# A change to a kernel

A Trainium2 kernel in raw Bass. Each change is traced through the code before it is run; then its result is given, and at the end why.

## The inputs

From the reference program:

~~~python
kernel_name = 'mk_adaln_d2_jaxref_r8_ba14d4'
~~~

The reference program's inputs, by name, type and shape:

~~~text
L0_attn_x: float32 [32, 256, 128]
L0_attn_Wq: float32 [128, 128]
L0_attn_Wk: float32 [128, 128]
L0_attn_Wv: float32 [128, 128]
L0_attn_Wo: float32 [128, 128]
L0_attn_ln_g: float32 [128]
L0_attn_ln_b: float32 [128]
L0_attn_head_scales: float32 [8]
L0_attn_head_dirs: float32 [8, 3]
L0_ffn_gate_w: bfloat16 [32, 128]
L0_ffn_bias: float32 [32]
L0_ffn_W1: bfloat16 [32, 128, 64]
L0_ffn_W3: bfloat16 [32, 128, 64]
L0_ffn_W2: bfloat16 [32, 64, 128]
L0_ffn_sw1: bfloat16 [64, 128]
L0_ffn_sw3: bfloat16 [64, 128]
L0_ffn_sw2: bfloat16 [128, 64]
L0_c: float32 [32, 128]
L0_wmod: float32 [128, 768]
L1_attn_Wk: float32 [128, 128]
L1_attn_bk: float32 [128]
L1_attn_Wq: float32 [128, 128]
L1_attn_bq: float32 [128]
L1_attn_Wv: float32 [128, 128]
L1_attn_bv: float32 [128]
L1_attn_Wbeta: float32 [16, 128]
L1_attn_bbeta: float32 [16]
L1_attn_conv_k: float32 [128, 4]
L1_attn_conv_q: float32 [128, 4]
L1_attn_conv_v: float32 [128, 4]
L1_attn_rms_w: float32 [8]
L1_attn_Wout: float32 [128, 128]
L1_attn_bout: float32 [128]
L1_ffn_norm_scale: float32 [128]
L1_ffn_w_router: float32 [8, 128]
L1_ffn_w_up: float32 [8, 704, 128]
L1_ffn_w_down: float32 [8, 128, 352]
L1_c: float32 [32, 128]
L1_wmod: float32 [128, 768]
~~~

## The kernel

This version passes the check below. Parts that the changes do not touch are left out, as marked.

~~~python
from contextlib import ExitStack
import numpy as np
import concourse.bass as bass
from concourse import mybir
F32 = mybir.dt.float32
BF16 = mybir.dt.bfloat16
U32 = mybir.dt.uint32
ALU = mybir.AluOpType
ACT = mybir.ActivationFunctionType
AX = mybir.AxisListType
B, T, D = 32, 256, 128
N = B * T
LN_EPS = 1e-5
RMS_EPS = 1e-6
CH = 512
# ... lines 16 to 18 left out
GROUPS, PER = 2, 4
SLOT = 32
KB = T // SLOT
NEG = -1e30
SCALE0 = 1.0 / DH0 ** 0.5
GEO_D = 3
E0, I0, K0, CAP = 32, 64, 4, 2 * 512 * 4 // 32
# ... lines 26 to 30 left out
def constants():
    p = np.arange(128)
    quad, slot = p // SLOT, p % SLOT
# ... lines 34 to 38 left out
    inv = (1.0 / np.float32(10000.0) ** (np.arange(0, DH0, 2, dtype=np.float32) / np.float32(DH0))).astype(np.float32)
# ... lines 40 to 56 left out
    at = 128 * np.arange(T // 128)[None, :] + p[:, None] + 1.0
# ... lines 58 to 70 left out
    own, none = np.where(late, NEG, 0.0), np.zeros((128, T))
# ... lines 72 to 74 left out
def table_columns(tables):
    at, out = 0, {}
# ... lines 77 to 85 left out
class Scope(ExitStack):
# ... lines 87 to 89 left out
    def sb(self, name, shape, dt=F32):
        return self.enter_context(self.nc.sbuf_tensor(f"{self.name}_{name}", shape, dt))
    def ps(self, name, shape=(128, 512), dt=F32):
        return self.enter_context(self.nc.psum_tensor(f"{self.name}_{name}", list(shape), dt))
    def sems(self, names, tag=""):
        made = {n: self.nc.alloc_semaphore(f"{self.name}_{n}{tag}") for n in names.split()}
        self.taken += made.values()
        return Named(made)
# ... lines 98 to 161 left out
class Rstd:
    STEPS = 3
# ... lines 164 to 180 left out
def run_roots(nc, dve, group, psums, eps, it, made=None):
# ... lines 182 to 201 left out
        before = 3 * Rstd.STEPS * it + 3 * n
# ... lines 203 to 219 left out
def load_phase(nc, dram, g):
    SIDE = PAR * TILES
    LAST = NCH // PAR - 1
    STEPS = 3
    ROOT = 3 * STEPS
    with Scope(nc, "load") as s:
        rows = s.sb("rows", [128, 4, PAR, TILES, D])
        unit = s.sb("unit", [128, PAR, TILES, D])
# ... lines 228 to 307 left out
        def _(act):
            def modulate(i):
                for par in both:
                    act.wait_ge(k[par].by_channel, i + 1)
                    if i > 2:
                        act.wait_ge(k[par].by_token, i - 2)
                        act.wait_ge(k[par].passed, i - 2)
                    for j in range(BPC):
                        b = batch(i, par, j)
                        last = nc.scalar.activation(h[:, i % 3, par, j * T:(j + 1) * T], channel[par][:, j * T:(j + 1) * T],
                                                    ACT.Identity, scale=g.mod[:, 0, 1, bass.ds(b, 1)],
                                                    bias=g.mod[:, 0, 0, bass.ds(b, 1)])
                    last.then_inc(k[par].modulated, 1)
            def norm2(i):
                run = i + 1
                act.wait_ge(c.shift, run + 1)
                for par in both:
# ... lines 325 to 327 left out
                    for r in range(TILES):
                        j = SIDE + par * TILES + r
                        last = nc.scalar.activation(unit2[:, par, r, :], token[par][:, 128 * r:128 * r + 128], ACT.Identity,
                                                    scale=y[:, run % 2, j:j + 1], bias=shift[:, run % 2, j:j + 1])
                    last.then_inc(k[par].unit2, 1)
            def affine(i):
                for par in both:
                    act.wait_ge(k[par].by_channel2, i + 1)
                    nc.scalar.activation(g.xnT[:, cols(i, par)], channel2[par][:, :], ACT.Identity,
                                         scale=ln[:, 0:1], bias=ln[:, 1:2]).then_inc(k[par].xn, 1)
# ... lines 338 to 411 left out
        def _(pool):
            def norm(i, run, first):
                pool.wait_ge(c.shift, run + 1)
                for par in both:
                    pool.wait_ge(rows_in(i, par), 16 * (i // 4 + 1))
                    if i > 0:
                        pool.wait_ge(k[par].by_channel, i)
                    for r in range(TILES):
                        j = first + par * TILES + r
                        last = nc.gpsimd.tensor_scalar(unit[:, par, r, :], rows[:, i % 4, par, r, :], y[:, run % 2, j:j + 1],
                                                       shift[:, run % 2, j:j + 1], ALU.mult, ALU.add)
                    last.then_inc(k[par].unit, 1)
# ... lines 424 to 429 left out
BANKS = 3
ROW_OFF = [SLOT * n * (n + 1) // 2 for n in range(KB + 1)]
EARLY_OFF = [SLOT * n * (n - 1) // 2 for n in range(KB + 1)]
def attention_phase(nc, dram, g):
    with Scope(nc, "attn") as s:
# ... lines 435 to 457 left out
        PITCH = T + SLOT
        turned = s.sb("turned", [128, 2, GROUPS, KB * PITCH])
# ... lines 460 to 464 left out
        score = [s.ps(f"score{i}") for i in range(BANKS)]
# ... lines 466 to 481 left out
        def _(pe):
# ... lines 483 to 510 left out
            def scores(b, par, gr):
                pe.wait_ge(by_group[gr].q_diag, b + 1)
                pe.wait_ge(k.k_ready, b + 1)
                for bank in range(BANKS):
                    pe.wait_ge(by_bank[bank].att_exp, GROUPS * b + gr)
                    here = [n for n, (at, _, _) in KEYS_AT.items() if at == bank]
                    for n in here[1::2]:
                        _, c, size = KEYS_AT[n]
                        pair = score[bank][:, c - size:c + size].rearrange("p (n j) -> p n j", n=2)
                        nc.tensor.matmul(pair, g.t("ident_bf"), g.t("mask_pair").rearrange("p (n j) -> p n j", n=2)[:, :, T - size:T],
                                         start=n == here[1], stop=False)
                    for n in here:
                        _, c, size = KEYS_AT[n]
                        last = nc.tensor.matmul(score[bank][:, c:c + size], q_diag[:, gr, n], kk[:, par, 0:size],
                                                start=False, stop=n == here[-1])
                    last.then_inc(by_bank[bank].scored, 1)
# ... lines 527 to 559 left out
        def _(act):
            act.wait_ge(k.cleared, 2)
            def geo_exps(b, par, gr):
# ... lines 563 to 565 left out
                for n in range(1, KB):
                    nc.scalar.activation(p_geo[:, gr, EARLY_OFF[n]:EARLY_OFF[n + 1]],
                                         kp_wide[:, par, gr, 0:n, :].rearrange("p n i -> p (n i)"), ACT.Exp,
                                         scale=geo_cols[:, par, 0, n, gr:gr + 1], bias=geo_cols[:, par, 1, n, gr:gr + 1])
# ... lines 570 to 572 left out
            def att_exps(b, gr):
                act.wait_ge(by_group[gr].att_turned, b)
                for bank in range(BANKS):
                    act.wait_ge(by_bank[bank].max_read, GROUPS * b + gr + 1)
                    for n, (at, c, size) in KEYS_AT.items():
                        if at == bank:
                            last = nc.scalar.activation(p_att[:, gr, ROW_OFF[n]:ROW_OFF[n + 1]],
                                                        score[at][:, c:c + SLOT * (n + 1)], ACT.Exp, bias=mx[:, gr, n:n + 1])
                    last.then_inc(by_bank[bank].att_exp, 1)
            def front(b, par):
                act.wait_ge(k.rows_made, b + 1)
                act.wait_ge(k.geo_cols, b)
                nc.scalar.activation(geo_rows[:, :, :].rearrange("p s t -> p (s t)"), q_rows_ps[:, :], ACT.Copy)\
# ... lines 586 to 588 left out
                nc.scalar.activation(less_qp[:, :], q_rows_ps[:, 0:T], ACT.Copy, scale=-1.0).then_inc(k.less_qp, 1)
                act.wait_ge(k.kp_made, b + 1)
                nc.scalar.activation(kp_wide[:, par].rearrange("p g n i -> p (g n i)"), k_wide_ps[:, :], ACT.Copy)\
# ... lines 592 to 604 left out
        def _(dve):
            nc.vector.memset(v_diag[:, :, :, :, :], 0.0).then_inc(k.cleared, 1)
            nc.vector.memset(mx[:, :, :], 0.0).then_inc(k.cleared, 1)
            dve.wait_ge(k.cleared, 2)
            for h in range(PER):
                nc.vector.memset(v_diag[SLOT * h:SLOT * h + SLOT, :, :, h, DH0:DH0 + 1], 1.0).then_inc(k.ones, 1)
            dve.wait_ge(k.w_in, 64)
# ... lines 612 to 645 left out
            def read_max(b, gr):
                for bank in range(BANKS):
                    dve.wait_ge(by_bank[bank].scored, GROUPS * b + gr + 1)
                    for at, c, size, n in ((0, 0, 256, 6), (1, 0, 192, 4), (1, 384, 64, 0), (2, 0, 128, 2)):
                        if at == bank:
                            last = nc.vector.tensor_reduce(mx[:, gr, n:n + 2], score[at][:, c:c + 2 * size]
                                                           .rearrange("p (n j) -> p n j", n=2), AX.X, ALU.max, negate=True)
                    last.then_inc(by_bank[bank].max_read, 1)
            def by_key(kind, gr):
                return turned[:, kind, gr, 0:KB * T].rearrange("p (j q) -> p j q", q=T)
# ... lines 656 to 663 left out
            def turn_geo(b, gr):
# ... lines 665 to 669 left out
                nc.vector.transpose(turned[:, 1, gr, :].rearrange("p (n i) -> p n i", i=PITCH)[:, :, 0:SLOT], p_own[:, gr])\
# ... lines 671 to 675 left out
            def coefs(b):
# ... lines 677 to 681 left out
                nc.vector.tensor_tensor(grouped, grouped, share[:, :, :].rearrange("p g s -> p (g s)")[:, :, None]
                                        .to_broadcast([128, 2 * GROUPS, KB]), ALU.mult).then_inc(k.coef, 1)
# ... lines 684 to 723 left out
        def _(pool):
            def diagonal(out, rows, mask, size):
                return nc.gpsimd.tensor_tensor(out, rows[:, :, None, :].to_broadcast([128, KB, PER, size]),
                                               mask[:, None, :, None].to_broadcast([128, KB, PER, size]), ALU.mult)
            def combine(b):
                pool.wait_ge(k.coef, b + 1)
                nc.gpsimd.tensor_tensor(ow[:, :, :, :].rearrange("p g n d -> p (g n) d"),
                                        oT[:, :, :, 0:DH0].rearrange("p g n d -> p (g n) d"),
                                        coef[:, :, :].rearrange("p g n -> p (g n)")[:, :, None]
                                        .to_broadcast([128, 2 * GROUPS * KB, DH0]), ALU.mult).then_inc(k.weighted, 1)
# ... lines 734 to 763 left out
            def geo(b, par):
# ... lines 765 to 770 left out
                by_query = [geo_cols[:, par, n, :, 0:GROUPS].rearrange("p n g -> p g n")[:, :, :, None].to_broadcast(shape)
# ... lines 772 to 778 left out
                nc.gpsimd.tensor_tensor(geo_own[:, par], geo_own[:, par], g.t("mask_own")[:, None, None, :].to_broadcast(shape),
                                        ALU.add).then_inc(k.geo_own, 1)
            pool.wait_ge(k.ones, PER)
# ... lines 782 to 792 left out
                    spread_queries(b + 1, 1 - par)
                    geo(b + 1, 1 - par)
            combine(B - 1)
class Chain:
    def __init__(self, eng, sem, per, it):
        self.eng, self.sem, self.per, self.it, self.n = eng, sem, per, it, 0
    def __call__(self, ins, wait=True):
        ins.then_inc(self.sem, 1)
        self.n += 1
        assert self.n <= self.per
        if wait:
            self.done()
    def done(self):
        self.eng.wait_ge(self.sem, self.per * self.it + self.n)
TILES = CH // 128
ROW = D + E0
# ... lines 809 to 815 stand in the diff
        gate_w = s.sb("gate_w", [128, E0], BF16)
        gate_wf = s.sb("gate_wf", [128, E0])
        bias = s.sb("bias", [128, E0])
        iota = s.sb("iota", [128, CAP], BF16)
        before = s.sb("before", [128, 128], BF16)
        ones = s.sb("ones", [128, 128], BF16)
        zero = s.sb("zero", [128, 13 * D])
        zero_bf = s.sb("zero_bf", [128, 128], BF16)
        sq = s.sb("sq", [128, PAR * CH])
        unit = s.sb("unit", [128, PAR * CH])
        turned_var = s.sb("turned_var", [128, PAR * RC, SLOT])
        root_v = s.sb("root_v", [128, PAR * RC])
# ... lines 828 to 843 stand in the diff
        place = s.sb("place", [128, SIDE, E0])
# ... lines 845 to 851 stand in the diff
        mid = s.ps("mid", (128, PAR * CH))
# ... lines 853 to 859 stand in the diff
        MASKED = 2 * SIDE + 5
# ... lines 861 to 866 stand in the diff
        def _(sp):
            sp.dma_start(gate_w[:, :], dram["gate_w"]).then_inc(c.w_in, 16)
            sp.dma_start(bias[:, :], dram["gate_bias"].to_broadcast([128, E0])).then_inc(c.w_in, 16)
            sp.wait_ge(c.zeroed, 1)
            for n in range(2):
                acc = g.acc[n].rearrange("(p r) c -> p (r c)", p=128)
                for i in range(5):
                    sp.dma_start(acc[:, i * 13 * D:(i + 1) * 13 * D], zero[:, :]).then_inc(c.zero_out, 16)
            sp.dma_start(g.rows[N:N + CAP, :], zero[:, 0:ROW]).then_inc(c.zero_out, 16)
# ... lines 876 to 882 stand in the diff
        def _(pe):
            pe.wait_ge(c.consts, 5)
            nc.tensor.matmul(slots_ps[:, 0:3 * E0], zero_bf[:, :], zero_bf[:, 0:3 * E0], start=True, stop=False)
            def norm(i):
                pe.wait_ge(c.rows_read, i)
                for par in range(PAR):
                    last = nc.tensor.matmul(mid[:, half(par)], g.t("center"), g.xT[:, chunk(i, par)], start=True, stop=True)
                last.then_inc(c.centered, 1)
                pe.wait_ge(c.squared, i + 1)
                for par in range(PAR):
                    last = nc.tensor.matmul(var[:, half(par)], g.t("mean"), sq[:, half(par)], start=True, stop=True)
# ... lines 894 to 899 stand in the diff
                for j in range(SIDE):
                    last = nc.tensor.transpose(mid[:, 128 * j:128 * j + 128], g.xnT[:, tile(i, j)], g.t("ident"))
                last.then_inc(c.turned, 1)
            def count(i):
                pe.wait_ge(c.route, STEPS * i + MASKED)
                if i > 0:
                    pe.wait_ge(c.placed, i)
                    pe.wait_ge(c.counted, i)
                flat = mask[:, :, :].rearrange("p j e -> p (j e)")
                nc.tensor.matmul(counts[:, 0:WIDTH], before[:, :], flat, start=True, stop=False)
                for d in range(1, SIDE + 1):
                    last = nc.tensor.matmul(counts[:, d * E0:WIDTH], ones[:, :], flat[:, 0:WIDTH - d * E0],
# ... lines 912 to 933 stand in the diff
        @block.scalar
        def _(act):
            def squares(i):
                act.wait_ge(c.centered, i + 1)
                act.wait_ge(c.var, i)
                nc.scalar.activation(sq[:, :], mid[:, :], ACT.Square).then_inc(c.squared, 1)
            def modulate(i):
                act.wait_ge(c.unit, i + 1)
                for j in range(PAR * BPC):
                    b = i * (PAR * BPC) + j
                    last = nc.scalar.activation(g.xnT[:, bass.ds(b * T, T)], unit[:, j * T:(j + 1) * T], ACT.Identity,
                                                scale=g.mod[:, 0, 4, bass.ds(b, 1)], bias=g.mod[:, 0, 3, bass.ds(b, 1)])
# ... lines 946 to 982 stand in the diff
            nc.vector.memset(zero[:, :], 0.0).then_inc(c.zeroed, 1)
            nc.vector.memset(base[:, :], 0.0).then_inc(c.cleared, 1)
            nc.vector.memset(zero_bf[:, :], 0.0).then_inc(c.consts, 1)
            nc.vector.memset(mask[:, SIDE, :], 0.0).then_inc(c.consts, 1)
            nc.vector.tensor_copy(before[:, :], g.t("before")).then_inc(c.consts, 1)
            nc.vector.tensor_copy(ones[:, :], g.t("ones")).then_inc(c.consts, 1)
            nc.vector.tensor_copy(iota[:, :], g.t("iota")[:, 0:CAP]).then_inc(c.cleared, 1)
            dve.wait_ge(c.w_in, 32)
            nc.vector.tensor_copy(gate_wf[:, :], gate_w[:, :]).then_inc(c.consts, 1)
            dve.wait_ge(c.cleared, 2)
            def norm(i):
                dve.wait_ge(c.var, i + 1)
                nc.vector.transpose(turned_var[:, :, :].rearrange("p n i -> p (n i)"), var[:, :]).then_inc(c.var_turned, 1)
                dve.wait_ge(c.var_turned, i + 1)
                nc.vector.tensor_scalar(root_v[:, :], turned_var[:, :, 0], LN_EPS, None, ALU.add).then_inc(c.v, 1)
                dve.wait_ge(c.v, i + 1)
                if i > 0:
                    dve.wait_ge(c.inv, i)
                nc.vector.tensor_scalar(root_y[:, :].bitcast(mybir.dt.int32), root_v[:, :].bitcast(mybir.dt.int32),
                                        -0.5, Rstd.MAGIC, ALU.mult, ALU.add).then_inc(c.guess, 1)
                dve.wait_ge(c.guess, i + 1)
                for n in range(Rstd.STEPS):
                    done = ROOT * i + 3 * n
                    if done:
                        dve.wait_ge(c.newton, done)
                    nc.vector.scalar_tensor_tensor(root_t[:, :], root_y[:, :], -0.5, root_y[:, :], ALU.mult, ALU.mult)\
                        .then_inc(c.newton, 1)
                    dve.wait_ge(c.newton, done + 1)
                    nc.vector.tensor_tensor(root_t[:, :], root_t[:, :], root_v[:, :], ALU.mult).then_inc(c.newton, 1)
                    dve.wait_ge(c.newton, done + 2)
                    nc.vector.scalar_tensor_tensor(root_y[:, :], root_t[:, :], 1.5, root_y[:, :], ALU.add, ALU.mult)\
                        .then_inc(c.newton, 1)
                dve.wait_ge(c.newton, ROOT * (i + 1))
                if i > 0:
                    dve.wait_ge(c.unit, i)
                nc.vector.transpose(inv[:, :].rearrange("p (n i) -> p n i", i=SLOT),
                                    root_y[:, :, None].to_broadcast([128, PAR * RC, SLOT])).then_inc(c.inv, 1)
                dve.wait_ge(c.inv, i + 1)
                if i > 0:
                    dve.wait_ge(c.modulated, i)
                nc.vector.tensor_tensor(unit[:, :], mid[:, :], inv[:, :], ALU.mult).then_inc(c.unit, 1)
# ... lines 1024 to 1030 stand in the diff
                then.done()
                nc.vector.tensor_copy(seen[:, :], top[:, 0, 0:1])
                for j in range(SIDE):
# ... lines 1034 to 1056 stand in the diff
                nc.vector.tensor_tensor(place[:, :, :], counts[:, 0:SIDE * E0].rearrange("p (j e) -> p j e", e=E0),
# ... lines 1058 to 1080 stand in the diff
            dve.wait_ge(c.held, 1)
            nc.vector.tensor_scalar(free[:, :], held[:, 0, :], -1.0, 1.0, ALU.mult, ALU.add).then_inc(c.tail, 1)
            nc.vector.scalar_tensor_tensor(held[:, 1, :], held[:, 2, :], 128.0, held[:, 1, :], ALU.mult, ALU.add)\
                .then_inc(c.tail, 1)
            dve.wait_ge(c.tail, 2)
            nc.vector.scalar_tensor_tensor(held[:, 1, :], free[:, :], g.t("past"), held[:, 1, :], ALU.mult, ALU.add)\
                .then_inc(c.tail, 1)
            dve.wait_ge(c.tail, 3)
            nc.vector.tensor_copy(g.slot_token[:, :], held[:, 1, :])
# ... lines 1090 to 1102 stand in the diff
    LAST = E0 // PAR - 1
    AHEAD = 8
    with Scope(nc, "exp") as s:
        w13_bf = s.sb("w13_bf", [128, E0, 2 * I0], BF16)
        w2_bf = s.sb("w2_bf", [I0, E0, D], BF16)
        sw_bf = s.sb("sw_bf", [128, 2, I0], BF16)
        sw2_bf = s.sb("sw2_bf", [I0, D], BF16)
        w13 = s.sb("w13", [128, E0, 2 * I0])
        w2 = s.sb("w2", [I0, E0, D])
        sw = s.sb("sw", [128, 2, I0])
        sw2 = s.sb("sw2", [I0, D])
        rows = s.sb("rows", [128, E0 * ROW])
        y = s.sb("y", [128, E0 * D])
        xgT = s.sb("xgT", [128, PAR, 128])
        gate = s.sb("gate", [I0, PAR, 128])
        hid = s.sb("hid", [I0, PAR, 128])
        gate_s = s.sb("gate_s", [I0, CH])
        hid_s = s.sb("hid_s", [I0, CH])
        turned = s.ps("turned")
# ... lines 1122 to 1124 left out
        c = s.sems("w_in sw_ready w13 w2 turned x_copied up gate hid down y up_s gate_s hid_s shared x_done added0 added1")
        gathered = [s.sems("gathered", n).gathered for n in range(LAST + 1)]
# ... lines 1127 to 1129 left out
        def _(sp):
            sp.dma_start(sw_bf[:, :, :], dram["sw13"]).then_inc(c.w_in, 16)
            sp.dma_start(sw2_bf[:, :], dram["sw2"]).then_inc(c.w_in, 16)
            sp.dma_start(w13_bf[:, :, :], dram["w13"]).then_inc(c.w_in, 16)
            sp.dma_start(w2_bf[:, :, :], dram["w2"]).then_inc(c.w_in, 16)
        @block.gpsimd
        def _(pool):
            def gather(e):
                nc.gpsimd.indirect_dma_start(rows[:, e * ROW:(e + 1) * ROW], None, g.rows,
# ... lines 1139 to 1154 left out
        def _(pe):
            def turn(i):
                pe.wait_ge(gathered[i], 16 * PAR)
                pe.wait_ge(c.x_copied, i)
                for par in range(PAR):
                    e = i * PAR + par
                    last = nc.tensor.transpose(turned[:, par * 128:(par + 1) * 128], rows[:, e * ROW:e * ROW + D], g.t("ident"))
                last.then_inc(c.turned, 1)
            def make_up(i):
# ... lines 1164 to 1166 left out
                for half in range(2):
                    for par in range(PAR):
                        at = (half * PAR + par) * 128
                        last = nc.tensor.matmul(up[i % 2][0:I0, at:at + 128], w13[:, i * PAR + par, half * I0:(half + 1) * I0],
# ... lines 1171 to 1201 left out
        def _(act):
            def copy_x(i):
                act.wait_ge(c.turned, i + 1)
                act.wait_ge(c.up, i)
                nc.scalar.activation(xgT[:, :, :].rearrange("p n t -> p (n t)"), turned[:, 0:PAR * 128], ACT.Copy).then_inc(c.x_copied, 1)
# ... lines 1207 to 1215 left out
            act.wait_ge(c.w_in, 64)
            nc.scalar.activation(sw2[:, :], sw2_bf[:, :], ACT.Copy).then_inc(c.sw_ready, 1)
            nc.scalar.activation(w2[:, :, :], w2_bf[:, :, :], ACT.Copy).then_inc(c.w2, 1)
# ... lines 1219 to 1226 left out
        def _(dve):
            dve.wait_ge(c.w_in, 64)
# ... lines 1229 to 1235 left out
            def output(i):
                dve.wait_ge(c.down, i + 1)
                for par in range(PAR):
                    e = i * PAR + par
                    nc.vector.tensor_scalar(y[:, e * D:(e + 1) * D], down[i % 2][:, par * D:(par + 1) * D],
                                            rows[:, e * ROW + D + e:e * ROW + D + e + 1], None, ALU.mult).then_inc(c.y, 1)
# ... lines 1242 to 1261 left out
def project_phase(nc, dram, g):
    LEAD = CONV - 1
    HEADS = H1
    SUMS = PAR * TILES * HEADS
    STEPS = 3
    ROOT = 3 * STEPS
    SIDE = PAR * TILES
    RING = 4
    with Scope(nc, "proj") as s:
# ... lines 1271 to 1273 left out
        bias = s.sb("bias", [128, 4])
        taps = s.sb("taps", [128, 3, CONV])
        last_bias = s.sb("last_bias", [128, 3])
        rows = s.sb("rows", [128, PAR, 2, TILES, D])
# ... lines 1278 to 1283 left out
        unit = s.sb("unit", [128, PAR, TILES, D])
# ... lines 1285 to 1290 left out
        inv = s.sb("inv", [128, 2, HEADS, PAR * TILES])
# ... lines 1292 to 1296 left out
        wide = s.ps("wide")
        c = s.sems("w_in wide zeroed picks stats moments norm_v own guess newton shift length inv_made narrow narrow_out"
                   " tapped tap_added")
        k = [s.sems("rows_in summed turned x_added x_out by_token unit by_channel modulated made0 made1 made2 made3"
# ... lines 1301 to 1303 left out
        LAST = NCH // PAR - 1
# ... lines 1305 to 1307 left out
        def widened(n, par):
            return made[2 + n] if par else wide
        @block.sync
        def _(sp):
            for dst, name in ((w[:, :, :], "w1_qkv"), (wb[:, :], "w_beta"), (bias[:, :], "b1"), (taps[:, :, :], "taps")):
                sp.dma_start(dst, dram[name]).then_inc(c.w_in, 16)
            for i in range(0, NCH // PAR):
                for par in both:
                    if i > 0:
                        sp.wait_ge(k[par].turned, i)
                    for n in range(2):
                        sp.dma_start(rows[:, par, n], g.acc[n][cols(i, par), :].rearrange("(r p) c -> p r c", p=128))\
# ... lines 1320 to 1326 left out
        def _(pe):
            pe.wait_ge(c.wide, 2)
            def turn(i):
                for par in both:
                    pe.wait_ge(k[par].summed, i + 1)
                    if i > 0:
                        pe.wait_ge(k[par].modulated, i)
                    for r in range(TILES):
                        last = nc.tensor.transpose(front[par][:, 128 * r:128 * r + 128], rows[:, par, 0, r, :], g.t("ident"))
                    last.then_inc(k[par].turned, 1)
# ... lines 1337 to 1343 left out
            def channels(i):
                for par in both:
                    pe.wait_ge(k[par].unit, i + 1)
                    for r in range(TILES):
                        last = nc.tensor.transpose(front[par][:, 128 * r:128 * r + 128], unit[:, par, r, :], g.t("ident"))
# ... lines 1349 to 1438 left out
        def _(act):
            act.wait_ge(c.wide, 2)
            act.wait_ge(c.zeroed, 1)
            def norm(i):
                act.wait_ge(c.shift, i + 1)
                for par in both:
                    act.wait_ge(k[par].by_token, i + 1)
                    if i > 0:
                        act.wait_ge(k[par].by_channel, i)
                    for r in range(TILES):
                        j = par * TILES + r
                        last = nc.scalar.activation(unit[:, par, r, :], front[par][:, 128 * r:128 * r + 128], ACT.Identity,
                                                    scale=root_y[:, j:j + 1], bias=shift[:, j:j + 1])
                    last.then_inc(k[par].unit, 1)
            def modulate(i):
                for par in both:
                    act.wait_ge(k[par].by_channel, i + 1)
                    if i > 0:
                        act.wait_ge(k[par].made3, i)
                    for j in range(BPC):
                        b = i * (PAR * BPC) + par * BPC + j
                        last = nc.scalar.activation(h3[:, par, j * T:(j + 1) * T], front[par][:, j * T:(j + 1) * T],
                                                    ACT.Identity, scale=g.mod[:, 1, 1, bass.ds(b, 1)],
                                                    bias=g.mod[:, 1, 0, bass.ds(b, 1)])
                    last.then_inc(k[par].modulated, 1)
            def pads(i, n):
                for par in both:
# ... lines 1466 to 1475 left out
                    nc.scalar.activation(kept[n][:, cols(i, par)], result[:, :], ACT.Identity, scale=taps[:, n, LEAD:CONV],
                                         bias=last_bias[:, n:n + 1])\
# ... lines 1478 to 1507 left out
            def tap_values(i):
                for tap in range(LEAD):
                    for par in both:
# ... lines 1511 to 1514 left out
                        nc.scalar.activation(tapped[:, use % RING], pad[:, par, 2, :, tap:tap + T], ACT.Copy,
                                             scale=taps[:, 2, tap:tap + 1]).then_inc(c.tapped, 1)
# ... lines 1517 to 1537 left out
        def _(dve):
# ... lines 1539 to 1564 left out
            def roots(run, norm, lengths):
# ... lines 1566 to 1581 left out
                for n in range(STEPS):
                    done = ROOT * run + 3 * n
# ... lines 1584 to 1596 left out
            def convolve(i, n):
                for tap in range(LEAD):
                    for par in both:
                        done = (k[par].conv0, k[par].conv1)[n]
# ... lines 1601 to 1607 left out
            def invert(i):
                flat = inv[:, :, :, :].rearrange("p n h j -> p (n h j)")
# ... lines 1610 to 1620 left out
            def scale(i, n, par):
# ... lines 1622 to 1694 left out
def delta_phase(nc, dram, g):
# ... lines 1696 to 1704 left out
    with Scope(nc, "delta") as s:
# ... lines 1706 to 1786 left out
        def _(act):
# ... lines 1788 to 1794 left out
            def own_values(i, group, d):
# ... lines 1796 to 1799 left out
                ins = nc.scalar.activation(v_own[:, group % 2, d], by_token(g.vT, first, GT), ACT.Copy,
                                           scale=g.t("less_own")[:, d:d + 1])
                if d == DH1 - 1:
                    ins.then_inc(k.v_in, 1)
            def scale(i, t):
# ... lines 1805 to 1809 left out
                nc.scalar.activation(sW[:, t % 4, :], W[:, t % 4].rearrange("p d b -> p (d b)"), ACT.Copy,
                                     scale=g.t("step")[:, bass.ds(step, 1)]).then_inc(k.scaled, 1)
# ... lines 1812 to 1821 left out
            def body(i):
                for pp in range(8):
                    group, place = pp // 4, pp % 4
# ... lines 1825 to 1841 left out
        def _(dve):
# ... lines 1843 to 1856 left out
            def product(i, pp, h):
                pair = 8 * i + pp
# ... lines 1859 to 1865 left out
            def change(i, pp, h):
                pair = 8 * i + pp
# ... lines 1868 to 1871 left out
            def update(i, pp, h, n):
                pair = 8 * i + pp
# ... lines 1874 to 1884 left out
            def body(i):
                for pp in range(8):
                    pair = 8 * i + pp
# ... lines 1888 to 1929 left out
def mix_phase(nc, dram, g):
    I32 = mybir.dt.int32
    HEADS = H1
    SIDE = PAR * TILES
    STEPS = 3
    ROOT = 3 * STEPS
    RMS, NORM, HEAD = slice(0, SIDE), slice(SIDE, 2 * SIDE), slice(2 * SIDE, 2 * SIDE + SIDE * HEADS)
    ROUTE = 17
    MASKED = 14
    FAR = -3.0e38
    LAST = NCH // PAR - 1
    PIECES = 4
    with Scope(nc, "mix") as s:
# ... lines 1943 to 1954 left out
        on = s.sb("on", [128, PAR, CH])
        mixed = s.sb("mixed", [128, PAR, CH])
        unit = s.sb("unit", [128, PAR, TILES, D])
        h4 = s.sb("h4", [128, PAR, CH])
        rows = s.sb("rows", [128, 2, PAR, TILES, K1, ROW1])
        ids = s.sb("ids", [128, N // 128, K1], U32)
        slot = s.sb("slot", [128, N // 128 * K1], U32)
# ... lines 1962 to 1971 left out
        before = s.sb("before", [128, 128], BF16)
        ones = s.sb("ones", [128, 128], BF16)
        score = s.sb("score", [128, SIDE, E1])
# ... lines 1975 to 1979 left out
        onehot = s.sb("onehot", [128, SIDE, K1, E1])
        mask = s.sb("mask", [128, SIDE + 1, E1], BF16)
        less = s.sb("less", [128, SIDE, E1 + K1])
        ex = s.sb("ex", [128, SIDE, E1 + K1])
        total = s.sb("total", [128, SIDE])
        place = s.sb("place", [128, SIDE, E1])
        own = s.sb("own", [128, SIDE, K1, E1])
        place_of = s.sb("place_of", [128, SIDE, K1])
        base = s.sb("base", [128, E1])
        mid = [s.ps(f"mid{par}") for par in range(PAR)]
# ... lines 1990 to 1994 left out
        logits, counts = small[:, 0:SIDE * E1], small[:, SIDE * E1:(2 * SIDE + 1) * E1]
# ... lines 1996 to 2141 left out
            def norm(i):
                act.wait_ge(c.shift, i + 1)
                for par in both:
                    act.wait_ge(k[par].by_token, i + 1)
                    if i > 0:
                        act.wait_ge(k[par].by_channel, i)
                    for r in range(TILES):
                        j = par * TILES + r
                        last = nc.scalar.activation(unit[:, par, r, :], front[par][:, 128 * r:128 * r + 128], ACT.Identity,
                                                    scale=root_y[:, (i + 1) % 2, SIDE + j:SIDE + j + 1],
                                                    bias=shift[:, (i + 1) % 2, j:j + 1])
                    last.then_inc(k[par].unit, 1)
# ... lines 2154 to 2159 left out
            def modulate(i, par):
                act.wait_ge(k[par].by_channel, i + 1)
                if i > 0:
                    act.wait_ge(k[par].turned, i)
                    act.wait_ge(k[par].skipped, i)
                for j in range(BPC):
                    b = i * (PAR * BPC) + par * BPC + j
                    last = nc.scalar.activation(h4[:, par, j * T:(j + 1) * T], front[par][:, j * T:(j + 1) * T],
                                                ACT.Identity, scale=g.mod[:, 1, 4, bass.ds(b, 1)],
                                                bias=g.mod[:, 1, 3, bass.ds(b, 1)])
                last.then_inc(k[par].modulated, 1)
# ... lines 2171 to 2176 left out
            def copy_rows(i, par):
                if par == 0:
                    act.wait_ge(c.newton, ROOT * (i + 3))
                act.wait_ge(k[par].turned, i + 1)
                if i > 1:
                    for done in sent:
                        act.wait_ge(done, 16 * SIDE * K1 // 2 * (i - 1))
                for r in range(TILES):
                    j = par * TILES + r
                    last = nc.scalar.activation(rows[:, i % 2, par, r, :, 0:D],
                                                rowt[par][:, None, 128 * r:128 * r + 128].to_broadcast([128, K1, D]),
                                                ACT.Copy, scale=root_y[:, i % 2, j:j + 1])
                last.then_inc(k[par].rows_read, 1)
# ... lines 2190 to 2225 left out
            nc.vector.tensor_copy(before[:, :], g.t("before")).then_inc(c.consts, 1)
            nc.vector.tensor_copy(ones[:, :], g.t("ones")).then_inc(c.consts, 1)
            nc.vector.memset(mask[:, SIDE, :], 0.0).then_inc(c.consts, 1)
            nc.vector.tensor_scalar(from_end[:, :], g.t("iota")[:, 0:E1], -1.0, float(E1), ALU.mult, ALU.add).then_inc(c.consts, 1)
            nc.vector.tensor_scalar(base[:, :], g.t("iota")[:, 0:E1], float(CAP1), None, ALU.mult).then_inc(c.consts, 1)
# ... lines 2231 to 2366 left out
                table(nc.vector.scalar_tensor_tensor(used[:, :], g.t("iota")[:, 0:E1], -float(CAP1), base[:, :], ALU.mult, ALU.add))
# ... lines 2368 to 2370 left out
                table(nc.vector.tensor_tensor_scan(ends[:, :], g.t("ones")[:, 0:E1], used[:, :], 0.0, ALU.mult, ALU.add), wait=False)
                table(nc.vector.tensor_scalar(jump[:, :], used[:, :], -128.0, float(CAP1), ALU.mult, ALU.add))
                table(nc.vector.tensor_tensor(past[:, :, :], g.t("iota")[:, :, None].to_broadcast([128, TILES1, E1]),
                                              ends[:, None, :].to_broadcast([128, TILES1, E1]), ALU.is_ge))
# ... lines 2375 to 2378 left out
                table(nc.vector.scalar_tensor_tensor(g.tile_row[:, :], g.t("iota"), 128.0, first_row[:, :], ALU.mult, ALU.add))
# ... lines 2380 to 2405 left out
            nc.gpsimd.tensor_scalar(fill_id[:, :], g.t("iota")[:, 0:2 * E1], 128.0, g.t("row_no"), ALU.mult, ALU.add)\
# ... lines 2407 to 2573 left out
        rows = s.sb("rows", [128, PAR, K1, TILES, D])
# ... lines 2575 to 2577 left out
        done = s.sb("done", [128, PAR, TILES, D])
# ... lines 2579 to 2661 left out
    turned = lambda w: w.reshape(H0, DH0, D)[:, turn].reshape(D, D)
# ... lines 2663 to 2690 left out
def build(nc, dram, out):
# ... lines 2692 to 2694 left out
    with ExitStack() as ctx:
# ... lines 2696 to 2698 left out
        def t(name):
            if name in cols:
                return g.tab[:, cols[name][0]:cols[name][1]]
            return g.tab_bf[:, cols_bf[name][0]:cols_bf[name][1]]
        g.t = t
        g.mod = ctx.enter_context(nc.sbuf_tensor("mod", [128, 2, 6, B], F32))
# ... lines 2705 to 2707 left out
        g.rows = nc.dram_tensor("rows", (N + CAP, ROW), F32, kind="Internal").ap()
# ... lines 2709 to 2744 left out
~~~

## The check

Each version is built for the chip and then run in the instruction-level simulator with its race detector on. The run must end, and the outputs must be finite and agree with the reference within bounds. A version can fail by a data race, a semaphore race, a deadlock, NaN or inf, wrong values, a read of memory that it has not written, or a refusal by the build. The simulator fills memory that was never written with NaN and refuses most reads of bytes that still belong to an earlier tile. The race detector takes semaphore waits and drains, with what follows from them, as order. Queue order serves between TensorE's matmuls and transposes, except in the row-tile case below; on another engine it does not order a compute instruction's write after an earlier compute instruction's read, whatever the distance. It also counts as data races, when nothing orders them, two engines on one PSUM bank and 32-partition quadrant, reads included; two matmuls from different row tiles of one tiling mode into one bank and quadrant; and two Pool instructions in which different Q7 cores both read or both write the same 16 partitions, the cores being counted from each operand's start partition. A wait on an engine's compute instruction covers its earlier compute instructions. Most reads of SBUF or PSUM bytes last written under another tensor's name are refused, padding included.

## Change 1, to the kernel above

~~~diff
--- before.py
+++ after.py
@@ -809,7 +809,6 @@
 def route_phase(nc, dram, g):
     SIDE = PAR * TILES
     CHOICES = SIDE * K0
-    BY_ACT = 5 * K0
     LAST = NCH // PAR - 1
     WIDTH = (SIDE + 1) * E0
     with Scope(nc, "route") as s:
@@ -828,16 +827,15 @@
         root_y = s.sb("root_y", [128, PAR * RC])
         root_t = s.sb("root_t", [128, PAR * RC])
         inv = s.sb("inv", [128, PAR * CH])
-        rows = s.sb("rows", [128, SIDE, ROW])
-        score = s.sb("score", [128, SIDE, E0])
+        rows = s.sb("rows", [128, 2, SIDE, ROW])
+        score = s.sb("score", [128, 2, SIDE, E0])
         biased = s.sb("biased", [128, SIDE, E0])
         top = s.sb("top", [128, SIDE, 8])
         top_at = s.sb("top_at", [128, SIDE, 8], U32)
         chosen = s.sb("chosen", [128, SIDE, K0])
-        onehot = s.sb("onehot", [128, SIDE, K0, E0], BF16)
         two = s.sb("two", [128, SIDE, 2, E0], BF16)
         mask = s.sb("mask", [128, SIDE + 1, E0], BF16)
-        by_expert = s.sb("by_expert", [128, 3, CHOICES, E0], BF16)
+        by_expert = s.sb("by_expert", [128, 2, 3, CHOICES, E0], BF16)
         gates = s.sb("gates", [128, SIDE, E0])
         total = s.sb("total", [128, SIDE])
         seen = s.sb("seen", [128, 1])
@@ -845,7 +843,7 @@
         base = s.sb("base", [128, E0])
         own = s.sb("own", [128, SIDE, K0, E0])
         slot = s.sb("slot", [128, CHOICES])
-        off = s.sb("off", [128, BY_ACT, CAP], BF16)
+        off = s.sb("off", [128, CHOICES, CAP], BF16)
         by_slot = s.sb("by_slot", [128, CHOICES, CAP], BF16)
         held = s.sb("held", [128, 3, E0])
         free = s.sb("free", [128, E0])
@@ -853,7 +851,7 @@
         var = s.ps("var", (128, PAR * CH))
         logits, counts, slots_ps = s.ps("logits"), s.ps("counts"), s.ps("slots_ps")
         c = s.sems("w_in zeroed consts cleared zero_out rows_out centered squared var var_turned v guess newton inv unit modulated"
-                   " logits turned score rows_read route mask placed counted owned slot spread off by_act by_dve slots_added"
+                   " logits turned score rows_read route mask placed counted owned slot spread off by_slot slots_added"
                    " slots_done held tail")
         block = s.block()
         STEPS = 2 * SIDE + 11
@@ -861,6 +859,7 @@
         ROOT = 3 * Rstd.STEPS
         pair = lambda i: bass.ds(i * (PAR * CH), PAR * CH)
         chunk = lambda i, par: bass.ds(i * (PAR * CH) + par * CH, CH)
+        onehots = lambda i: by_expert[:, i % 2, 0].rearrange("p (j c) e -> p j c e", c=K0)
         half = lambda par: slice(par * CH, (par + 1) * CH)
         tile = lambda i, j: bass.ds(i * (PAR * CH) + 128 * j, 128)
         @block.sync
@@ -876,7 +875,7 @@
             for i in range(0, LAST + 1):
                 sp.wait_ge(c.rows_read, i + 1)
                 sp.wait_ge(c.route, STEPS * (i + 1))
-                sp.dma_start(g.rows[pair(i), :].rearrange("(r p) c -> p r c", p=128), rows[:, :, :]).then_inc(c.rows_out, 16)
+                sp.dma_start(g.rows[pair(i), :].rearrange("(r p) c -> p r c", p=128), rows[:, i % 2, :, :]).then_inc(c.rows_out, 16)
             sp.wait_ge(c.rows_out, 16 * (LAST + 1))
             sp.wait_ge(c.zero_out, 16 * 11)
         @block.tensor
@@ -894,6 +893,7 @@
                 last.then_inc(c.var, 1)
             def score_and_turn(i):
                 pe.wait_ge(c.modulated, i + 1)
+                pe.wait_ge(c.score, i)
                 for j in range(SIDE):
                     last = nc.tensor.matmul(logits[:, j * E0:(j + 1) * E0], g.xnT[:, tile(i, j)], gate_wf[:, :], start=True, stop=True)
                 last.then_inc(c.logits, 1)
@@ -912,22 +912,22 @@
                                             start=False, stop=d == SIDE)
                 last.then_inc(c.mask, 1)
             def add_slots(i):
-                pe.wait_ge(c.by_act, i + 1)
-                pe.wait_ge(c.by_dve, i + 1)
-                pe.wait_ge(c.spread, 3 * (i + 1))
+                pe.wait_ge(c.by_slot, i + 1)
+                pe.wait_ge(c.spread, 2 * (i + 1))
                 for n in range(CHOICES):
-                    last = nc.tensor.matmul(slots_ps[:, 0:3 * E0], by_slot[:, n, :], by_expert[:, :, n, :], start=False, stop=False)
+                    last = nc.tensor.matmul(slots_ps[:, 0:3 * E0], by_slot[:, n, :], by_expert[:, i % 2, :, n, :], start=False, stop=False)
                 last.then_inc(c.slots_added, 1)
-            norm(0)
-            score_and_turn(0)
+            for i in range(2):
+                norm(i)
+                score_and_turn(i)
             for i in range(0, LAST + 1):
-                if i < LAST:
-                    norm(i + 1)
+                if i + 2 <= LAST:
+                    norm(i + 2)
                 count(i)
                 if i > 0:
                     add_slots(i - 1)
-                if i < LAST:
-                    score_and_turn(i + 1)
+                if i + 2 <= LAST:
+                    score_and_turn(i + 2)
             add_slots(LAST)
             nc.tensor.matmul(slots_ps[:, 0:3 * E0], zero_bf[:, :], zero_bf[:, 0:3 * E0], start=False, stop=True)\
                 .then_inc(c.slots_done, 1)
@@ -946,37 +946,40 @@
                 last.then_inc(c.modulated, 1)
             def scores(i):
                 act.wait_ge(c.logits, i + 1)
-                act.wait_ge(c.route, STEPS * i)
-                nc.scalar.activation(score[:, :, :].rearrange("p j e -> p (j e)"), logits[:, 0:SIDE * E0], ACT.Sigmoid)\
+                if i > 1:
+                    act.wait_ge(c.route, STEPS * (i - 1))
+                nc.scalar.activation(score[:, i % 2].rearrange("p j e -> p (j e)"), logits[:, 0:SIDE * E0], ACT.Sigmoid)\
                     .then_inc(c.score, 1)
             def copy_rows(i):
                 act.wait_ge(c.turned, i + 1)
-                act.wait_ge(c.rows_out, 16 * i)
-                nc.scalar.activation(rows[:, :, 0:D], mid[:, :].rearrange("p (j c) -> p j c", c=D), ACT.Copy).then_inc(c.rows_read, 1)
+                if i > 1:
+                    act.wait_ge(c.rows_out, 16 * (i - 1))
+                nc.scalar.activation(rows[:, i % 2, :, 0:D], mid[:, :].rearrange("p (j c) -> p j c", c=D), ACT.Copy).then_inc(c.rows_read, 1)
             def spread(i):
                 act.wait_ge(c.cleared, 2)
                 act.wait_ge(c.slot, i + 1)
-                if i > 0:
-                    act.wait_ge(c.by_act, i)
-                for n in range(BY_ACT):
+                act.wait_ge(c.by_slot, i)
+                for n in range(CHOICES):
                     last = nc.scalar.activation(off[:, n, :], iota[:, :], ACT.Square, scale=-1.0, bias=slot[:, n:n + 1])
                 last.then_inc(c.off, 1)
                 act.wait_ge(c.off, i + 1)
                 act.wait_ge(c.slots_added, i)
-                nc.scalar.activation(by_slot[:, 0:BY_ACT, :], off[:, :, :], ACT.Relu, scale=-1.0, bias=g.t("ones")[:, 0:1])\
-                    .then_inc(c.by_act, 1)
-            squares(0)
-            modulate(0)
-            scores(0)
+                nc.scalar.activation(by_slot[:, :, :], off[:, :, :], ACT.Relu, scale=-1.0, bias=g.t("ones")[:, 0:1])\
+                    .then_inc(c.by_slot, 1)
+            for i in range(2):
+                squares(i)
+                modulate(i)
+                scores(i)
+                copy_rows(i)
             for i in range(0, LAST + 1):
-                copy_rows(i)
-                if i < LAST:
-                    squares(i + 1)
+                if i + 2 <= LAST:
+                    squares(i + 2)
                 if i > 0:
                     spread(i - 1)
-                if i < LAST:
-                    modulate(i + 1)
-                    scores(i + 1)
+                if i + 2 <= LAST:
+                    modulate(i + 2)
+                    scores(i + 2)
+                    copy_rows(i + 2)
             spread(LAST)
         @block.vector
         def _(dve):
@@ -1024,7 +1027,7 @@
             def choose(i):
                 then = Chain(dve, c.route, STEPS, i)
                 dve.wait_ge(c.score, i + 1)
-                then(nc.vector.tensor_tensor(biased[:, :, :], score[:, :, :], bias[:, None, :].to_broadcast([128, SIDE, E0]), ALU.add))
+                then(nc.vector.tensor_tensor(biased[:, :, :], score[:, i % 2], bias[:, None, :].to_broadcast([128, SIDE, E0]), ALU.add))
                 nc.vector.tensor_copy(seen[:, :], biased[:, 0, 0:1])
                 for j in range(SIDE):
                     then(nc.vector.max(top[:, j, :], biased[:, j, :]), wait=False)
@@ -1034,23 +1037,26 @@
                     then(nc.vector.max_index(top_at[:, j, :], top[:, j, :], biased[:, j, :]), wait=False)
                 then.done()
                 then(nc.vector.tensor_copy(chosen[:, :, :], top_at[:, :, 0:K0]))
-                dve.wait_ge(c.spread, 3 * i)
-                then(nc.vector.tensor_tensor(onehot[:, :, :, :].rearrange("p j c e -> p (j c) e"),
+                if i > 1:
+                    dve.wait_ge(c.spread, 2 * (i - 1))
+                    dve.wait_ge(c.slots_added, i - 1)
+                then(nc.vector.tensor_tensor(by_expert[:, i % 2, 0],
                                              g.t("iota")[:, None, 0:E0].to_broadcast([128, CHOICES, E0]),
                                              chosen[:, :, :].rearrange("p j c -> p (j c)")[:, :, None].to_broadcast([128, CHOICES, E0]),
                                              ALU.is_equal))
                 if i > 0:
                     dve.wait_ge(c.mask, i)
                 with nc.allow_low_precision(reason="sums of one-hot rows are 0 or 1"):
-                    then(nc.vector.tensor_tensor(two[:, :, :, :], onehot[:, :, 0:2, :], onehot[:, :, 2:4, :], ALU.add))
+                    then(nc.vector.tensor_tensor(two[:, :, :, :], onehots(i)[:, :, 0:2, :], onehots(i)[:, :, 2:4, :], ALU.add))
                     then(nc.vector.tensor_tensor(mask[:, 0:SIDE, :], two[:, :, 0, :], two[:, :, 1, :], ALU.add))
                 assert then.n == MASKED
-                then(nc.vector.tensor_tensor(gates[:, :, :], mask[:, 0:SIDE, :], score[:, :, :], ALU.mult))
+                then(nc.vector.tensor_tensor(gates[:, :, :], mask[:, 0:SIDE, :], score[:, i % 2], ALU.mult))
                 then(nc.vector.tensor_reduce(total[:, :], gates[:, :, :], AX.X, ALU.add))
                 then(nc.vector.tensor_scalar(total[:, :], total[:, :], 1e-12, None, ALU.max))
                 then(nc.vector.reciprocal(total[:, :], total[:, :]))
-                dve.wait_ge(c.rows_out, 16 * i)
-                then(nc.vector.tensor_tensor(rows[:, :, D:ROW], gates[:, :, :], total[:, :, None].to_broadcast([128, SIDE, E0]), ALU.mult))
+                if i > 1:
+                    dve.wait_ge(c.rows_out, 16 * (i - 1))
+                then(nc.vector.tensor_tensor(rows[:, i % 2, :, D:ROW], gates[:, :, :], total[:, :, None].to_broadcast([128, SIDE, E0]), ALU.mult))
                 then(nc.vector.tensor_copy(seen[:, :], total[:, 0:1]))
             def rank(i):
                 dve.wait_ge(c.mask, i + 1)
@@ -1058,23 +1064,19 @@
                                         base[:, None, :].to_broadcast([128, SIDE, E0]), ALU.add).then_inc(c.placed, 1)
                 dve.wait_ge(c.placed, i + 1)
                 nc.vector.tensor_tensor(base[:, :], base[:, :], counts[:, SIDE * E0:WIDTH], ALU.add).then_inc(c.counted, 1)
-                nc.vector.tensor_tensor(own[:, :, :, :], onehot[:, :, :, :], place[:, :, None, :].to_broadcast([128, SIDE, K0, E0]),
+                nc.vector.tensor_tensor(own[:, :, :, :], onehots(i), place[:, :, None, :].to_broadcast([128, SIDE, K0, E0]),
                                         ALU.mult).then_inc(c.owned, 1)
                 dve.wait_ge(c.owned, i + 1)
                 dve.wait_ge(c.counted, i + 1)
                 if i > 0:
                     dve.wait_ge(c.off, i)
                 nc.vector.tensor_reduce(slot[:, :], own[:, :, :, :].rearrange("p j c e -> p (j c) e"), AX.X, ALU.add).then_inc(c.slot, 1)
-                dve.wait_ge(c.slot, i + 1)
-                dve.wait_ge(c.slots_added, i)
-                for n in range(BY_ACT, CHOICES):
-                    last = nc.vector.tensor_scalar(by_slot[:, n, :], iota[:, :], slot[:, n:n + 1], None, ALU.is_equal)
-                last.then_inc(c.by_dve, 1)
             norm(0)
+            norm(1)
             for i in range(0, LAST + 1):
                 choose(i)
-                if i < LAST:
-                    norm(i + 1)
+                if i + 2 <= LAST:
+                    norm(i + 2)
                 rank(i)
             dve.wait_ge(c.slots_done, 1)
             nc.vector.tensor_copy(held[:, :, :].rearrange("p v e -> p (v e)"), slots_ps[:, 0:3 * E0]).then_inc(c.held, 1)
@@ -1090,13 +1092,14 @@
         @block.gpsimd
         def _(pool):
             wide = lambda ap: ap.to_broadcast([128, CHOICES, E0])
-            flat = onehot[:, :, :, :].rearrange("p j c e -> p (j c) e")
             for i in range(0, LAST + 1):
-                pool.wait_ge(c.slots_added, i)
+                if i > 1:
+                    pool.wait_ge(c.slots_added, i - 1)
                 pool.wait_ge(c.route, STEPS * i + MASKED - 2)
-                nc.gpsimd.tensor_tensor(by_expert[:, 0], flat, wide(g.t("ones")[:, 0:1, None]), ALU.mult).then_inc(c.spread, 1)
-                nc.gpsimd.tensor_tensor(by_expert[:, 1], flat, wide(g.t("row_no")[:, :, None]), ALU.mult).then_inc(c.spread, 1)
-                nc.gpsimd.tensor_tensor(by_expert[:, 2].rearrange("p (j c) e -> p j c e", c=K0), onehot[:, :, :, :],
+                at = i % 2
+                nc.gpsimd.tensor_tensor(by_expert[:, at, 1], by_expert[:, at, 0], wide(g.t("row_no")[:, :, None]), ALU.mult)\
+                    .then_inc(c.spread, 1)
+                nc.gpsimd.tensor_tensor(by_expert[:, at, 2].rearrange("p (j c) e -> p j c e", c=K0), onehots(i),
                                         g.t("tile_no")[:, bass.ds(i * SIDE, SIDE)][:, :, None, None].to_broadcast([128, SIDE, K0, E0]),
                                         ALU.mult).then_inc(c.spread, 1)
 def experts_phase(nc, dram, g):
~~~

### Trace

1. Hunks in order.
- `BY_ACT` is removed.
- `rows`, `score` and `by_expert` gain a slot axis of 2; `onehot` goes.
- `off` grows to CHOICES rows.
- Semaphores `by_act` and `by_dve` become `by_slot`.
- `onehots(i)` views `by_expert[:, i % 2, 0]`.
- The SP store reads `rows[:, i % 2]`.
- `score_and_turn` gains `wait_ge(c.score, i)`.
- `add_slots` waits `by_slot` and `spread` 2(i+1); PE runs two chunks ahead.
- ACT: slotted `score` and `rows`, all of `by_slot`, a new order.
- DVE `choose` writes the one-hot into `by_expert`, with relaxed waits.
- DVE `rank` loses its `by_slot` part and the waits `c.slot` i+1 and `c.slots_added` i.
- Pool does two products per trip.

2. Numbers. E0=32, K0=4, CAP=128, ROW=160, TILES=4. PAR is in lines left out. With PAR=2: SIDE=8, CHOICES=32, LAST=7, STEPS=27, MASKED=21. `mid` 2 banks, `var` 2, three single banks: 7 of 8, which fits. Chain count: 1 + 8 + 8 + `chosen` (18) + one-hot (19) + 2 = 21 = MASKED, then 6 more = 27 = STEPS. The diff keeps this count, and `MASKED - 2` = 19 is still the one-hot.

3. Space. Per partition `rows` +5120 B, `score` +1024 B, `by_expert` +6144 B, `onehot` −2048 B, `off` 12 rows × 256 B = +3072 B: 13312 B more. The global tensors are left out, so the total cannot be formed.

4. Can the queues deadlock? Orders:
PE: n0 st0 n1 st1, then n2 count0 st2, n3 count1 add0 st3, and so on.
ACT: sq0 mod0 sc0 cp0 sq1 mod1 sc1 cp1, then sq2 mod2 sc2 cp2, sq3 spread0 mod3 sc3 cp3.
DVE: n0 n1, then choose0 n2 rank0, choose1 n3 rank1.
- PE n1 needs `rows_read` 1 from cp0, which needs `turned` 1 from st0: met. PE n2 needs cp1: met.
- count0 needs `route` 21 from choose0, which follows DVE n1 and needs `score` 1: met.
- st2 needs mod2, which needs `unit` 3 from DVE n2, which needs `var` 3 from PE n2, ahead of count0. sc2 needs `route` 27; cp2 needs `rows_out` 16, which needs `route` 27 and cp0: met.
- PE n3 needs cp2 and sq3. count1 needs choose1, rank0. add0 needs spread0 (`slot` 1 from rank0) and `spread` 2. st3 needs mod3, behind spread0 and DVE n3.
- choose2 needs `slots_added` 1 from add0, which depends on nothing after choose1 and sq3. choose(i) likewise needs add(i−2), issued after count(i−1).
- End: i=6 has count6, add5; i=7 has count7, add6, then add7 waits `by_slot` 8 and `spread` 16, the totals of 8 spreads and 8 pool trips.
No cycle appears.

5. Is `mid` shared safely? PE norm(i) writes after `rows_read` i, so copy_rows(i−1) is done. The transposes of st(i) follow `modulated` i+1, which follows `unit` i+1, DVE's read of `mid`. That DVE read follows `var` i+1, which follows `squared` i+1, so ACT's and DVE's reads are apart. copy_rows(i) waits `turned` i+1. `var`: the write in norm(i+1) follows cp(i), st(i), mod(i), unit(i), which come after `var_turned` i+1. Closed by `pe.wait_ge(c.rows_read, i)`.

6. `logits` and `counts`. st(i) waits `score` i, so scores(i−1) has finished reading. count(i) waits `placed` i and `counted` i, both DVE reads of rank(i−1). Ordered.

7. `score` slots. scores(i) writes slot i%2, last read in choose(i−2), whose chain ends at STEPS(i−1): the wait is exactly that. i=2 waits 27, i=7 waits 162, the end of choose5.

8. `rows` slots. copy_rows(i) and the gate write wait `rows_out` 16(i−1). Can two stores share the count? The Trainium skill, "DMA: Bandwidth & Descriptors", warns that two DMAs in flight on one semaphore can fill each other's count, so a wait for the first can pass before it has landed. Store 0 is issued at `rows_read` 1 and `route` 27. Store 1 is issued at `rows_read` 2 and `route` 54. In the passing code copy_rows(1) and choose(1) waited `rows_out` 16, so store 1 followed store 0. Now both waits stand under `if i > 1`, and SP has no wait between its `dma_start` calls.

9. Is store 1 ordered after store 0 through another path? `route` 54 is choose1's end. choose1 waits `score` 2, `mask` 1 and the chain. Before it on DVE stand choose0, n2 and rank0. n2 waits `var` 3 (PE n2, after cp1 and sq2) and `modulated` 2. rank0 waits `mask` 1 from count0. None passes through cp2, the first waiter on `rows_out`: PE n3 waits for cp2, but count0 stands ahead of n3, and DVE n3 stands after choose1. So store 1 is unordered against store 0's completion and against cp2's wait.

10. Follow it. `act.wait_ge(c.rows_out, 16 * (i - 1))` at i=2 waits 16. The increments of store 0 and of store 1 can both contribute, since store 1 may be issued before that wait passes. The same holds for DVE's wait of 16 in choose2, though cp2 comes earlier. By the same skill page, completion is not FIFO per issuing engine, so 16 does not prove that store 0 has read slot 0, which cp2 overwrites. Later trips: store 2 needs `rows_read` 3, which follows the wait for 16. cp3 waits 32; store 2 needs choose2, which needs count1 after PE n3, and nothing in it depends on cp3. The pattern repeats at every level up to 96. This is a wait that different increments can meet.

11. `by_expert`. The one-hot write of choose(i) into slot i%2 waits `spread` 2(i−1) (Pool trip i−2) and `slots_added` i−1 (add i−2). DVE's own earlier read in rank(i−2) is covered by `wait_ge(c.owned, i + 1)`. Pool's writes wait `slots_added` i−1. add(i) reads plane 0 after `spread` 2(i+1), which follows the one-hot. Pool reads plane 0 twice from start partition 0, so each core keeps its own 16 partitions. All three planes are written under `by_expert` before add(i). The matmul operand has three runs of 32 elements, stride 1024, as before.

12. Removed waits in `rank`. `slot` is rewritten by DVE after `off` i, ACT's read. `own` is rewritten in rank(i) after the reduce of rank(i−1) read it; the wait `c.slot` i+1 is gone. Between them choose(i) waits on its chain instructions, later DVE instructions, and a wait on an engine's compute instruction covers its earlier compute instructions. `place` is covered by `owned`. Closed.

13. `off` and `by_slot`. spread(i) waits `by_slot` i before rewriting `off`, `off` i+1 before reading it, and `slots_added` i before rewriting `by_slot`. relu(1−(slot−iota)²) is 1 at equality and 0 elsewhere for integers, matching the removed `is_equal`. `mask` is single and choose(i) waits `mask` i.

14. Weighing. The engine-side buffers close, and no cycle exists. The remaining fault is `c.rows_out`: with `rows` double-slotted, two stores can be in flight on one semaphore. It is first met at copy_rows(2), whose wait for 16 is unordered with store 1's increments. A data race on `rows` slot 0 is the consequence and ranks second, since the wait precedes the overwrite. The forecast is a semaphore race.

Verdict before the run: it fails with a semaphore race (chance of passing: 14 in 100).

### Result

The version failed with a semaphore race.

~~~text
SemaphoreRace: SP (I-10236) increments semaphore 105:route_rows_out from 16 to 32 and is not ordered after Activation (I-10859)'s wait for it >= 16, which can be met by SP (I-10233) (incremented it to 16) and also by this update: on hardware the wait may pass after either.
~~~

## Trying a fix

Step 10 found this fault. Activation's wait for `rows_out` >= 16 is in `copy_rows(2)`; store 0 raises it to 16, and unordered store 1 raises it from 16 to 32. A repair must order each store after the previous store's completion; the SP loop does this for both waiters.

~~~diff
--- before.py
+++ after.py
@@ -876,4 +876,5 @@
                 sp.wait_ge(c.rows_read, i + 1)
                 sp.wait_ge(c.route, STEPS * (i + 1))
+                sp.wait_ge(c.rows_out, 16 * i)
                 sp.dma_start(g.rows[pair(i), :].rearrange("(r p) c -> p r c", p=128), rows[:, i % 2, :, :]).then_inc(c.rows_out, 16)
             sp.wait_ge(c.rows_out, 16 * (LAST + 1))
~~~

Store i is now issued only after stores 0 to i-1 have raised `rows_out` to 16i. Every later increment follows those that the ACT and DVE waits for 16(i-1) counted, so neither can be met early. The new wait needs only earlier stores, so it adds no cycle, and the final total is unchanged. Both slots of `rows` remain. The risk is a second fault hidden by the first, in the relaxed DVE, Pool or PE waits. Chance of passing: 88 in 100.

The patched version passed the check.

The run confirms that `sp.wait_ge(c.rows_out, 16 * i)` removes the semaphore race and that the rest of the change passes the check; the patched version was not run on a chip. The cause's "must order each store after the previous store's completion" is too strong: a semaphore per slot of `rows` would do. The patch cures the fault but adds more order than needed, giving up the overlap of two stores.

## Why change 1 failed

The rule comes from the Trainium skill, "DMA: Bandwidth & Descriptors": up to 16 engines each add 1, so with two DMAs in flight on one semaphore a wait for the first one's count can be met by increments of both. Only a wait for the whole count of both shows that both are done. Before the change, `copy_rows(1)` waited for store 0 ahead of the `rows_read` that store 1 needs. After it, store 1 needs neither store 0's completion nor the wait for 16 in `copy_rows(2)`. On a chip that wait could pass before store 0 has read all of slot 0, which `copy_rows(2)` overwrites (not run).

The trace in hindsight. Steps 8 to 10 decided it. Step 8 is too broad in saying that SP has no wait between its `dma_start` calls: it waits for `rows_read` and `route` before each store, and only a wait on `rows_out` is missing there. Step 4 is loose in saying that add0 depends on nothing after sq3: it needs spread0, which stands behind sq3 on ACT, and the absence of a cycle still holds. Step 2 guessed PAR=2 from left-out lines; the race does not depend on it. Step 3 left the space total open; the build ran, so it fits. The data race on `rows` slot 0 is absent from the patched version, where store 1 waits for store 0 to complete, so the wait for 16 covers the store's read. That version keeps the `by_expert` and `rank` lines of steps 11 and 12, so the checker accepts them.

To carry over. When a DMA's SBUF buffer gains a second slot and the waits on its completion count are relaxed by one trip, check whether the next DMA on the same semaphore can be issued both before such a wait passes and before the DMAs that the wait counts have completed. If it can, give each slot its own semaphore, or, at the price of the overlap, let each DMA wait for the one before it.
